# A change to a kernel

A Trainium2 kernel in Tile. Each change is traced through the code before it is run; then its result is given, and at the end why.

## The inputs

The reference program's inputs, by name, type and shape:

~~~text
x: float32 [16, 1024, 64]
adj: float32 [16, 1024, 1024]
nodemask: bool [16, 1024]
L0_gnn_t: float32 []
L0_gnn_W1: float32 [128, 64]
L0_gnn_b1: float32 [64]
L0_gnn_W2: float32 [64, 64]
L0_gnn_b2: float32 [64]
L0_gnn_E1: float32 [128, 64]
L0_gnn_be1: float32 [64]
L0_gnn_E2: float32 [64, 1]
L0_gnn_be2: float32 [1]
L1_gnn_W1: float32 [64, 128]
L1_gnn_b1: float32 [128]
L1_gnn_W2: float32 [128, 64]
L1_gnn_b2: float32 [64]
~~~

## The kernel

This version passes the check below. Parts that the changes do not touch are left out, as marked.

~~~python
import functools
from contextlib import ExitStack
import numpy as np
import concourse.bass as bass
import concourse.tile as tile
from concourse import mybir
from concourse.ap import dram_disjoint_views
from concourse._compat import with_exitstack
F32 = mybir.dt.float32
F16 = mybir.dt.float16
BF16 = mybir.dt.bfloat16
I32 = mybir.dt.int32
# ... lines 13 to 19 left out
P = 128
N = 1024
NT = N // P
C = 64
H1 = 128
Q = 32
S = 32
CG = 4
WB = 11
NW = 3
HALF = 512
EPS = 1e-5
TAU_WEIGHTS = (0.25, 0.5, 0.25)
_CONSTS = {}
# ... lines 34 to 41 left out
def constants():
    p = np.arange(P)[:, None]
    m = np.arange(P)[None, :]
    same = p // Q == m // Q
# ... lines 46 to 61 left out
    sel = np.broadcast_to(N * (k == t) + 1.0 * (k == NT + t), (P, NT, P))
    put("sel", sel.reshape(P, NT * P))
    return out
OVERHEAD = 145.0
def merge_exchange(n):
    layers = []
    top = 1 << max(0, (n - 1).bit_length() - 1)
# ... lines 69 to 77 left out
    live, out = set(need), []
    for layer in reversed(layers):
        kept = [(a, b, a in live, b in live) for a, b in layer if a in live or b in live]
        for a, b, _, _ in kept:
# ... lines 82 to 86 left out
def grids(indices):
    left, out = set(indices), []
    while left:
# ... lines 90 to 110 left out
        _, n1, s1, m2, s2 = best
# ... lines 112 to 123 left out
    for kind in (("max", "min") if policy == 2 else ("min", "max")):
# ... lines 125 to 129 left out
    at = list(at)
# ... lines 131 to 143 left out
def network(n, inner):
# ... lines 145 to 149 left out
        for cost, at, ops in beam:
# ... lines 151 to 156 left out
    _, at, ops = min(beam, key=lambda v: v[0] + OVERHEAD * len(stretches(v[1], need)))
    return ops, stretches(at, need), len(need)
G = 4
ROWS = N + 1
W = C + 2
NX = N // 2 + W
BIG = 1e30
CAPS = {1: 14, 2: 10, 3: 8, 4: 7, 5: 6, 6: 5, 7: 3}
CLASSES = ((0, 8, 156, 16), (8, 8, 60, 16), (16, 16, 40, 8), (32, 32, 28, 4), (64, 64, 20, 2))
LIMITS = ((0, 156), (8, 60), (16, 40), (32, 28), (64, 20)) + tuple(
# ... lines 167 to 172 stand in the diff
class Board:
    def __init__(self):
        self.free = dict.fromkeys("VATGS", 0.0)
        self.written, self.read = {}, {}
        self.mark = 0.0
        self.moved = 0.0
        self.table = None
class Engine:
    def __init__(self, engine, key, board):
        self.engine, self.key, self.board = engine, key, board
# ... lines 183 to 250 left out
class Job:
    def __init__(self, gen, bias):
        self.gen, self.bias = gen, bias
        self.engine, self.gate, self.ready, self.over = "V", None, 0.0, False
def run_jobs(board, jobs):
    while not all(j.over for j in jobs):
# ... lines 257 to 265 left out
        before, board.mark = j.ready, 0.0
# ... lines 267 to 271 left out
        j.ready = board.mark
        engine, more = said if isinstance(said, tuple) else (said, None)
        if more is None and (engine or "V") != j.engine:
            j.ready += HOP
        j.engine = engine or "V"
# ... lines 277 to 282 left out
        for i in jobs:
            if i.gate and i.gate():
                i.gate = None
                i.ready = max(board.mark, before, i.ready)
def sparse(ctx, tc, x, adj, nodemask, w1a, b1a, w2a, b2a, w1b, b1b, w2b, b2b, consts, out,
           flag):
    nc = tc.nc
    B = x.shape[0]
    board = Board()
    V, A, T, GP, SY = (Engine(e, k, board) for e, k in zip(
        (nc.vector, nc.scalar, nc.tensor, nc.gpsimd, nc.sync), "VATGS"))
# ... lines 294 to 299 stand in the diff
        return psum.tile([P, N], F32, tag="bank2", name=name, bufs=1)
    ident = cp.tile([P, P], F32, name="s_ident")
    SY.dma_start(ident, consts[:, slice(*_CONSTS["ident"])])
# ... lines 303 to 323 stand in the diff
    def repeated(t, n):
        return t.unsqueeze(1).to_broadcast([C, n, C])
    four = cp.tile([4, 4], F16, name="s_four")
    V.tensor_copy(four, ident[:4, :4])
    half_ident = cp.tile([P, P], F32, name="s_half_ident")
# ... lines 329 to 339 stand in the diff
    SY.dma_start(w1b_sb, w1b)
    b1b_sb = cp.tile([H1, 1], F32, name="s_b1b")
    SY.dma_start(b1b_sb, b1b.rearrange("(c o) -> c o", o=1))
    w2b_sb = cp.tile([H1, C], F32, name="s_w2b")
# ... lines 344 to 350 stand in the diff
        V.tensor_copy(sel.rearrange("k t p -> k (t p)"), sel_f)
        off_diag = pool.tile([P, P], F16, name="off_diag")
        V.tensor_scalar(off_diag, ident, -1.0, 1.0, op0=ALU.mult, op1=ALU.add)
        V.tensor_tensor(desc[:, N - P:N], desc[:, N - P:N], off_diag, op=ALU.mult)
        mask_u8 = pool.tile([P, P], U8, name="mask_u8")
        SY.dma_start(mask_u8, nodemask.rearrange("b (t p) -> (b t) p", p=P))
# ... lines 357 to 360 left out
        V.memset(info, 0.0)
        V.tensor_copy(info[:, :, :, 1], pm[:, :P].rearrange("p (b t) -> p b t", t=NT))
        for t in range(NT):
            V.memset(info[:, :, t, 3], float(t * P))
        for b in range(B):
# ... lines 366 to 373 stand in the diff
    SY.dma_start(table.rearrange("(b n) w -> b n w", n=ROWS)[:, N, :], none)
    for b in range(G, B):
        A.dma_start(table[b * ROWS:b * ROWS + N, :].rearrange("(t p) w -> p t w", p=P), rows)
    tables = dram_disjoint_views(table, B // G)
    early = [dram.tile([ROWS, W], F32, name=f"early{b}") for b in range(G)]
    for t in early:
        SY.dma_start(t[N:ROWS, :], none[0:1, :])
    hub_scores = [dram.tile([B * n, NX], F32, name=f"hub_scores{c}")
                  for c, (_, n, _, _) in enumerate(CLASSES)]
    hub_infos = [dram.tile([B * n, HI], F32, name=f"hub_infos{c}")
                 for c, (_, n, _, _) in enumerate(CLASSES)]
    score_rows = [dram.tile([N, NX], F32, name=f"score_rows{b}") for b in range(B)]
    own_rows = [dram.tile([N, W], F32, name=f"own_rows{b}") for b in range(B)]
    writes = B * (NT - 1) + sum(B * n // P for _, n, _, _ in CLASSES)
    outs = iter(dram_disjoint_views(out, writes))
    def layernorm(pool, src, dst):
        K = src.shape[1]
        mean = pool.tile([P, K], F32, tag="ln_mean", name="ln_mean")
        V.tensor_reduce(mean, src, axis=AX.X, op=ALU.add)
        V.tensor_scalar(mean, mean, 1.0 / C, None, op0=ALU.mult)
        V.tensor_tensor(src, src, mean.unsqueeze(2).to_broadcast([P, K, C]), op=ALU.subtract)
# ... lines 395 to 398 left out
        V.tensor_reduce(var, dst, axis=AX.X, op=ALU.add)
# ... lines 400 to 404 left out
        y = pool.tile([P, K], F32, tag="ln_y", name="ln_y")
        V.reciprocal(y, e)
        V.tensor_tensor(e, y, y, op=ALU.mult)
        V.tensor_tensor(e, e, var, op=ALU.mult)
# ... lines 409 to 417 stand in the diff
                yield "S", lambda b=b: done["pre"] > b - 3
            inputs[b] = pool.tile([P, NT, C], F32, tag="x_sb", name="x_sb", bufs=3)
            if b:
                SY.dma_start(inputs[b], x[b].rearrange("(t p) c -> p t c", p=P))
            for t in range(NT):
                i = b * NT + t
                if i > 5:
                    yield "S", lambda i=i: min(done["score"], done["turn"] // 2 * 2) > i - 6
                tiles[i] = pool.tile([P, N], F32, tag="a_sb", name="a_sb", bufs=6)
# ... lines 427 to 430 left out
    def score_tiles(pool):
        for b in range(B):
            for t in range(NT):
                i = b * NT + t
                yield "V", lambda i=i: i in tiles and min(done["sign"], done["store"]) > i - 4
                yield "V", tiles[i]
                score = scores[i] = pool.tile([P, N], F16, tag="score", name="score", bufs=4)
                V.scalar_tensor_tensor(score, tiles[i], 0.0,
                                       desc[:, N - P - t * P:2 * N - P - t * P],
                                       op0=ALU.is_gt, op1=ALU.mult)
                done["score"] += 1
    def sign_tiles(pool):
        for i in range(B * NT):
            b, t = divmod(i, NT)
            yield "A", lambda i=i: done["score"] > i
            junk = pool.tile([P, N], BF16, tag="junk", name="junk")
            A.activation(junk, scores[i], AF.Sign, accum_out=counts[:, b, t:t + 1])
            done["sign"] += 1
    def store_tiles():
        for i in range(B * NT):
            b, t = divmod(i, NT)
            yield "S", lambda i=i: done["score"] > i
            SY.dma_start(score_rows[b][t * P:(t + 1) * P, :N // 2], scores[i].bitcast(F32))
            done["store"] += 1
    def turn_tiles(pool):
        for i in range(B * NT):
            first, hh = i // 2 * 2, i % 2
            yield "T", lambda i=i, first=first: first + 1 in tiles and done["message"] > i - 4
            yield "T", tiles[first + 1]
            aT = turned[i] = pool.tile([P, NT // 2, 2, P], F32, tag="aT", name="aT", bufs=4)
            pts = []
            for n in range(2):
                pt = bank("pt", "pt", 2)
                for kk in range(NT // 2):
                    jt = hh * (NT // 2) + kk
                    T.transpose(pt[:, kk * P:(kk + 1) * P],
                                tiles[first + n][:, jt * P:(jt + 1) * P], ident)
                pts.append(pt)
            yield "A"
            for n in range(2):
                A.copy(aT[:, :, n, :], pts[n].rearrange("p (a b) -> p a b", b=P))
            done["turn"] += 1
            yield "T", 0
    def message_tiles(pool):
        for b in range(B):
            for h in range(2):
                pn = bank("pn", "pn", 2)
                for k in range(NT // 2):
                    i = b * NT + h * (NT // 2) + k
                    yield "T", lambda i=i: done["turn"] > i
                    if k % 2 == 0:
                        for n in range(2):
                            T.transpose(pn[:C, (k + n) * P:(k + n + 1) * P],
                                        inputs[b][:, h * (NT // 2) + k + n, :], ident)
                    cols = slice(k // 2 * 2 * P, (k // 2 + 1) * 2 * P)
                    for kk in range(NT // 2):
                        jt = k % 2 * (NT // 2) + kk
                        T.matmul(pn[C:, cols], inputs[b][:, jt, :],
                                 turned[i][:, kk].rearrange("p n q -> p (n q)"),
                                 start=(jt == 0), stop=(jt == NT - 1))
                    done["message"] += 1
                if h == 0:
                    yield "A", lambda b=b: done["mlp"] >= b
                    nodes[b] = pool.tile([P, N], F32, tag="node", name="node")
                else:
                    yield "A"
                A.copy(nodes[b][:, h * HALF:(h + 1) * HALF], pn)
                nodes[b, h] = True
    def layer0(pool):
        for b in range(B):
            yield "T", lambda b=b: done["message"] >= (b + 1) * NT and (b, 1) in nodes
            node = nodes[b]
            pre = pool.tile([P, NT, C], F32, tag="pre", name="pre")
# ... lines 504 to 530 left out
            SY.dma_start(tables[b // G][b * ROWS:b * ROWS + N, :]
                         .rearrange("(t p) w -> p t w", p=P), rows)
            done["rows"] += 1
    def places(pool):
        for b in range(B):
            gi = b // G
            if b % G == 0:
                if gi > 3:
# ... lines 539 to 546 stand in the diff
            nkey = pool.tile([P, NT], F32, tag="nkey", name="nkey", bufs=2)
            V.scalar_tensor_tensor(nkey, m, -float(N), rev, op0=ALU.mult, op1=ALU.subtract)
            V.tensor_copy(info[:, b, :, 2], m)
            yield "A"
            krow = pool.tile([2 * NT, P], F16, tag="krow", name="krow", bufs=2)
# ... lines 552 to 557 left out
            place = pool.tile([P, NT], F32, tag="place", name="place", bufs=2)
# ... lines 559 to 574 left out
            turn4 = pool.tile([4, N], F16, tag="turn4", name="turn4")
# ... lines 576 to 579 left out
                T.matmul(pi[:, s * 4:s * 4 + 4], turn4[:, s * P:(s + 1) * P], four, start=True,
                         stop=True)
            yield "A"
# ... lines 583 to 629 stand in the diff
        V.scalar_tensor_tensor(gate, inf[:, 0:2, 2], 10.0, inf[:, 0:2, 1],
                               op0=ALU.is_gt, op1=ALU.mult)
        half = pool.tile([P, 2], I32, tag="half", name="half")
        V.tensor_scalar(half, inf[:, 0:2, 2], 1.0, None, op0=ALU.add)
        V.tensor_scalar(half, half, 1, None, op0=ALU.arith_shift_right)
        step = pool.tile([P, 2], F32, tag="step", name="step")
        V.tensor_tensor(step, half, gate, op=ALU.mult)
        at = pool.tile([P, 2, 2], F32, tag="at", name="at")
# ... lines 638 to 641 left out
        nb = pool.tile([P, N], F16, tag="nb", name="nb")
        V.tensor_scalar(nb, hub, 0.0, None, op0=ALU.is_gt)
        cnt = pool.tile([P, N], F16, tag="cnt", name="cnt")
        V.tensor_tensor_scan(cnt, nb, nb, 0.0, op0=ALU.add, op1=ALU.max)
        yield
# ... lines 647 to 654 stand in the diff
                                   op0=ALU.is_equal, op1=ALU.mult,
                                   accum_out=gone[:, 1, k:k + 1])
        for k in range(2):
            V.scalar_tensor_tensor(first, first, gone[:, 1, k:k + 1], first,
                                   op0=ALU.not_equal, op1=ALU.mult)
        removes = pool.tile([P, 2, 2], F32, tag="removes", name="removes", bufs=2)
        V.scalar_tensor_tensor(removes, gone, -1.0, top[:, 0:2].unsqueeze(2).to_broadcast([P, 2, 2]),
                               op0=ALU.mult, op1=ALU.add)
        places = [(mine, b * ROWS)] + ([(early[b], 0)] if b < G else [])
        at_row = pool.tile([P, 2, 2], I32, tag="at_row", name="at_row", bufs=2)
# ... lines 665 to 673 stand in the diff
                    out=where.rearrange("n (q k) -> (n q) k", k=2),
                    out_offset=bass.IndirectOffsetOnAxis(ap=at_row[:, n, s:s + 1], axis=0),
                    in_=removes[:, s, :], in_offset=None)
        yield
        has = pool.tile([P, 2, 2], F32, tag="has", name="has")
        V.tensor_scalar(has, gone, 0.0, None, op0=ALU.is_gt)
        own = grp.tile([P, 2], F32, tag=f"own{g}", name="own")
        V.tensor_tensor(own, has[:, :, 0], has[:, :, 1], op=ALU.add)
        hinf = pool.tile([P, HI], F32, tag="hinf", name="hinf", bufs=2)
        V.memset(hinf[:, 7:8], float(b * ROWS))
        V.memset(hinf[:, 8:], float(b * N))
        V.tensor_copy(hinf[:, 0:3], inf[:, 0, 0:3])
        V.tensor_copy(hinf[:, 3:4], own[:, 0:1])
        V.tensor_copy(hinf[:, 4:6], gone[:, 0, :])
# ... lines 688 to 701 stand in the diff
        full = [P, D, K, 2]
        hit = pool.tile(full, F32, tag="hit", name="hit")
        V.tensor_tensor(hit, X[:, :, :, C:], u["ids"].unsqueeze(1).unsqueeze(3).to_broadcast(full),
                        op=ALU.is_equal)
        fill = pool.tile([P, D, K], F32, tag="fill", name="fill")
        V.tensor_tensor(fill, hit[:, :, :, 0], hit[:, :, :, 1], op=ALU.add)
        V.tensor_scalar(fill, fill, BIG, None, op0=ALU.mult)
        last = pool.tile([P, K], F32, tag="last", name="last")
# ... lines 710 to 726 left out
        for d in range(1, D):
            for k in range(K):
                A.activation(X[:, d, k, :C], X[:, d, k, :C], AF.Identity, bias=fill[:, d, k:k + 1])
# ... lines 730 to 733 left out
        A.activation(near3, near3, AF.Relu, bias=1.0, scale=-1.0)
        u["sortable"] = True
        yield "V"
# ... lines 737 to 748 stand in the diff
            if n1 > 1:
                dims.append([s1 * inner, n1])
            if n2 > 1:
                dims.append([s2 * inner, n2])
            return bass.AP(tensor=t.tensor, offset=t.offset + a0 * inner,
                           ap=dims + [[1, inner]])
        for kind, sa, sb, d, so, (a0, n1, s1, n2, s2) in network(D, inner)[0]:
            to = a0 if kind == "min" else a0 + d
            V.tensor_tensor(wires(so, to, n1, s1, n2, s2), wires(sa, a0, n1, s1, n2, s2),
                            wires(sb, a0 + d, n1, s1, n2, s2),
                            op=ALU.min if kind == "min" else ALU.max)
            yield "V", 0
# ... lines 761 to 766 left out
    def finish(pool, u, tag, n):
        bufs, xs, wt = u["bufs"], u["xs"], u["wt"]
        _, D, K, _ = bufs[0].shape
        _, runs, need = network(D, K * W)
        yield from take(tag, "A")
        ps = bank("pa", tag, n)
        sums = ps[:, :K * C].rearrange("p (k c) -> p k c", c=C)
        wires = [bufs[i][:, d, :, :C] for d0, d1, i in runs for d in range(d0, d1)]
        T.matmul(sums, ident, xs, start=True, stop=False)
# ... lines 776 to 785 left out
        held[tag] = False
# ... lines 787 to 793 left out
        held[tag] = False
# ... lines 795 to 800 left out
        held[tag] = False
        yield from take(tag, "T")
        py = bank("py", tag, n)
        py3 = py[:, :K * C].rearrange("p (k c) -> p k c", c=C)
        T.matmul(py3, ones, repeated(b2b_sb, K), start=True, stop=False)
# ... lines 806 to 809 left out
        pre = pool.tile([P, K, C], F32, tag="pre1", name="pre1")
        V.tensor_tensor(pre, py3, u["mask"].unsqueeze(2).to_broadcast([P, K, C]), op=ALU.mult)
        held[tag] = False
        V.tensor_tensor(pre, pre, xs, op=ALU.add)
# ... lines 814 to 816 left out
        for k in range(K):
            GP.indirect_dma_start(
                out=next(outs).rearrange("b n c -> (b n) c"),
                out_offset=bass.IndirectOffsetOnAxis(ap=u["out_index"][k], axis=0),
                in_=y[:, k, :], in_offset=None)
    def hub_lists(pool, c, tiles, tag="hub_sc"):
        _, n, cap, graphs = CLASSES[c]
        K = len(tiles)
        hinf = pool.tile([P, K, HI], F32, tag="uhinf", name="uhinf", bufs=4)
        out_index = pool.tile([P, K], I32, tag="hout", name="hout", bufs=4)
        rounds = -(-cap // 8)
        index = pool.tile([P, K, rounds * 8], I32, tag="hub_ix", name="hub_ix")
        for k, tl in enumerate(tiles):
            rows = slice(tl * P, (tl + 1) * P)
            yield "S"
            sc = pool.tile([P, N], F16, tag=tag, name="hub_sc", bufs=1)
            SY.dma_start(sc.bitcast(F32), hub_scores[c][rows, :N // 2])
            SY.dma_start(hinf[:, k, :], hub_infos[c][rows, :])
            yield "V", sc
            ls = pool.tile([P, rounds * 8], F16, tag="hub_list", name="hub_list")
            for r in range(rounds):
                V.max(ls[:, r * 8:r * 8 + 8], sc)
                if r < rounds - 1:
                    V.match_replace(sc, ls[:, r * 8:r * 8 + 8], sc, 0.0)
                yield
            for q in range(2):
                V.scalar_tensor_tensor(ls, ls, hinf[:, k, 4 + q:5 + q], ls,
                                       op0=ALU.not_equal, op1=ALU.mult)
            lw = pool.tile([P, rounds * 8], F32, tag="hub_lw", name="hub_lw")
            V.tensor_scalar(lw, ls, -1.0, hinf[:, k, 6:7], op0=ALU.mult, op1=ALU.add)
            V.tensor_scalar(index[:, k], lw, float(N), hinf[:, k, 7:8], op0=ALU.min,
                            op1=ALU.add)
            V.tensor_tensor(out_index[:, k:k + 1], hinf[:, k, 0:1], hinf[:, k, 8:9], op=ALU.add)
        return dict(ids=hinf[:, :, 0], degree=hinf[:, :, 2], index=[index[:, k] for k in range(K)],
# ... lines 851 to 866 stand in the diff
            for d in range(1, D):
                GP.indirect_dma_start(out=X[:, d, k, :], out_offset=None, in_=src[k],
                                      in_offset=bass.IndirectOffsetOnAxis(
                                          ap=u["index"][k][:, d - 1:d], axis=0))
                n += 1
                if n % 3 == 0:
                    yield "G", 0
    def check_limits(pool):
        n = len(LIMITS)
        m = counts[:, :, :NT]
        many = pool.tile([P, n, B, NT], F32, tag="X0", name="many")
        for k, (_, most) in enumerate(LIMITS):
            V.tensor_scalar(many[:, k], m, float(most), None, op0=ALU.is_gt)
        sums = pool.tile([P, n, B], F32, name="sums")
        V.tensor_reduce(sums, many, axis=AX.X, op=ALU.add)
        total = bank("total", "pn", 2)
        full = pool.tile([P, P], F32, name="full")
        V.memset(full, 1.0)
        T.matmul(total[:, :n * B], full, sums.rearrange("p k b -> p (k b)"), start=True, stop=True)
        for k, (slots, _) in enumerate(LIMITS):
            V.tensor_scalar(sums[:, k, :], total[:, k * B:(k + 1) * B], float(slots), None,
                            op0=ALU.is_gt)
# ... lines 889 to 895 stand in the diff
    for gi in range(groups):
        for gs in ((0, 1), (2, 3)) if gi == 0 else ((0, 1, 2, 3),):
            for s in range(1, NT):
                parts = (gs[:2], gs[2:]) if s == 1 and len(gs) > 2 else (gs,)
                plan += [(gi, None, (s, part)) for part in parts]
                if gi == groups - 1 and s == 2:
                    plan += [(groups, 2, [tl]) for tl in range(B // CLASSES[2][3])]
        for c in (4, 3):
            per = G // CLASSES[c][3]
            plan.append((gi, c, [gi * per + k for k in range(per)]))
# ... lines 906 to 915 stand in the diff
        for n, i in enumerate(hubs):
            gi, c, what = plan[i]
            yield "S", lambda gi=gi: done["lists"] >= min((gi + 1) * G, B)
            if n > 1:
                yield "S", lambda n=n: done["fetch"] > hubs[n - 2]
            if n > 3:
                yield "S", lambda n=n: done["unit"] > hubs[n - 4]
            units[i] = yield from hub_lists(pool, c, what)
# ... lines 924 to 930 stand in the diff
            if i >= XBUFS:
                yield "G", lambda i=i: done["free"] > i - XBUFS
# ... lines 933 to 939 stand in the diff
            yield "V", lambda i=i: done["fetch"] > i
            if i > 3:
                yield "V", lambda i=i: done["unit"] > i - 4
            yield "V", units[i]["X"]
            yield from prepare(pool, units[i])
            done["prepare"] += 1
    def sorts(pool):
        for i in range(len(plan)):
            yield "V", lambda i=i: "sortable" in units.get(i, ())
# ... lines 949 to 955 stand in the diff
            yield "A", lambda i=i: min(done["sort"], done["prepare"]) > i
            def released():
                done["free"] += 1
# ... lines 959 to 986 stand in the diff
            fronts.close()
            late["pool"] = ctx.enter_context(tc.tile_pool(name="s_hubs", bufs=1))
# ... lines 989 to 1011 stand in the diff
    ctx: ExitStack,
    tc: tile.TileContext,
    x: bass.AP,
    adj: bass.AP,
    nodemask: bass.AP,
    w1a: bass.AP,
    b1a: bass.AP,
    w2a: bass.AP,
# ... lines 1020 to 1026 left out
):
    nc = tc.nc
    B = x.shape[0]
    V, A, T = nc.vector, nc.scalar, nc.tensor
    cp = ctx.enter_context(tc.tile_pool(name="cp", bufs=1))
    psum = ctx.enter_context(tc.tile_pool(name="psum", bufs=6, space=PSUM))
    psum_agg = ctx.enter_context(tc.tile_pool(name="psum_agg", bufs=1, space=PSUM))
    dram = ctx.enter_context(tc.tile_pool(name="dram", bufs=2, space=DRAM))
# ... lines 1035 to 1039 left out
    cf = cp.tile([P, _CONSTS["ids"][0]], F32, name="cf")
    nc.sync.dma_start(cf, consts[:, :_CONSTS["ids"][0]])
    def const(name, dtype):
        src = cf[:, slice(*_CONSTS[name])]
# ... lines 1044 to 1065 left out
    nc.gpsimd.iota(order, pattern=[[1, N]], base=0, channel_multiplier=0,
                   allow_small_or_imprecise_dtypes=True)
# ... lines 1068 to 1072 left out
    w1a_sb = cp.tile([C, 2, C], F32, name="w1a_sb")
    nc.sync.dma_start(w1a_sb, w1a.rearrange("(k c) h -> c k h", k=2))
    b1a_sb = cp.tile([C, 1], F32, name="b1a_sb")
    nc.sync.dma_start(b1a_sb, b1a.rearrange("(c o) -> c o", o=1))
    w2a_sb = cp.tile([C, C], F32, name="w2a_sb")
# ... lines 1078 to 1087 left out
    rows = B * NT
# ... lines 1089 to 1098 left out
        V.tensor_reduce(mean, src, axis=AX.X, op=ALU.add)
        V.tensor_scalar(mean, mean, 1.0 / C, None, op0=ALU.mult)
        xm = pool.tile([P, NT, C], F32, tag="ln_xm", name="ln_xm")
        V.tensor_tensor(xm, src, mean.unsqueeze(2).to_broadcast([P, NT, C]), op=ALU.subtract)
        sq = pool.tile([P, NT, C], F32, tag="ln_sq", name="ln_sq")
        V.tensor_tensor(sq, xm, xm, op=ALU.mult)
        var = pool.tile([P, NT], F32, tag="ln_var", name="ln_var")
        V.tensor_reduce(var, sq, axis=AX.X, op=ALU.add)
# ... lines 1107 to 1112 left out
        V.tensor_tensor(e, y, y, op=ALU.mult)
        V.tensor_tensor(e, e, var, op=ALU.mult)
        V.tensor_scalar(e, e, -0.5, 1.5, op0=ALU.mult, op1=ALU.add)
        V.tensor_tensor(y, y, e, op=ALU.mult)
        V.tensor_tensor(dst, xm, y.unsqueeze(2).to_broadcast([P, NT, C]), op=ALU.mult)
    def layer0(pool, b, x1, valid):
# ... lines 1119 to 1121 left out
        pre = pool.tile([P, NT, C], F32, tag="pre", name="pre", bufs=1)
# ... lines 1123 to 1137 left out
            at = pool.tile([P, 2], F32, tag="at", name="at")
# ... lines 1139 to 1194 left out
    def sort(pool, keys, rank):
        plan = list(stages())
        swaps = pool.tile([P, len(plan), HALF], F16, tag="swaps", name="swaps")
        cur = keys
        for k, (size, flip) in enumerate(plan):
            nxt = pool.tile([P, N], F32, tag="sorting", name="sorting", bufs=2)
            lo, hi = sides(cur, size, flip)
            nlo, nhi = sides(nxt, size, flip)
            sw = swaps[:, k, :].rearrange("p (n s) -> p n s", s=size // 2)
            V.tensor_tensor(sw, lo, hi, op=ALU.is_gt)
            V.tensor_tensor(nlo, lo, hi, op=ALU.min)
            V.tensor_tensor(nhi, lo, hi, op=ALU.max)
            cur = nxt
        back = order
        for k in range(len(plan) - 1, -1, -1):
            size, flip = plan[k]
            nxt = rank if k == 0 else pool.tile([P, N], F16, tag="ranking", name="ranking", bufs=2)
            lo, hi = sides(back, size, flip)
            nlo, nhi = sides(nxt, size, flip)
            move = pool.tile([P, HALF], F16, tag="move", name="move", bufs=2)
            mv = move.rearrange("p (n s) -> p n s", s=size // 2)
            V.tensor_tensor(mv, hi, lo, op=ALU.subtract)
            V.tensor_tensor(move, move, swaps[:, k, :], op=ALU.mult)
            V.tensor_tensor(nlo, lo, mv, op=ALU.add)
            V.tensor_tensor(nhi, hi, mv, op=ALU.subtract)
            back = nxt
        return cur
# ... lines 1222 to 1259 left out
        V.tensor_tensor(part_i, ones_i, rank_i, op=ALU.logical_shift_left)
# ... lines 1261 to 1282 left out
    def group_tables(pool, gg, bucket, word, parts):
        cs = slice(gg * CG, (gg + 1) * CG)
        full = [P, NT, CG, Q]
        tabs = pool.tile([P, 1 + NW, NT, P], BF16, tag="tabs", name="tabs")
        own = pool.tile([P, NT, P], BF16, tag="own", name="own")
# ... lines 1288 to 1292 left out
        V.tensor_tensor(own4, mine, every, op=ALU.is_equal)
# ... lines 1294 to 1297 left out
        full = [P, 3, CG, S]
# ... lines 1299 to 1313 left out
    def unit_values(pool, gg, h, tab, look, low, weight, agg, first, last):
# ... lines 1315 to 1327 left out
        for u in range(2):
            got = pool.tile([P, 1 + NW, 3, HALF], F16, tag="got", name="got")
            full = [P, 1 + NW, 3, HALF]
# ... lines 1331 to 1364 left out
    for pair in range(B // 2):
# ... lines 1366 to 1371 left out
        with tc.tile_pool(name=f"front{pair}", bufs=2) as pool:
# ... lines 1373 to 1376 left out
        with tc.tile_pool(name=f"sort{pair}", bufs=1) as pool:
            ranks(pool, x1, x1T, bucket, word, parts)
        agg = psum_agg.tile([P, 2, HALF], F32, tag="agg", name="agg")
        with tc.tile_pool(name=f"select{pair}", bufs=2) as pool, \
                tc.tile_pool(name=f"places{pair}", bufs=1) as one:
            units = [(s, g, h) for s in range(2) for g in range(C // CG) for h in range(2)]
# ... lines 1383 to 1401 left out
        with tc.tile_pool(name=f"back{pair}", bufs=2) as pool:
# ... lines 1403 to 1407 left out
                pre = pool.tile([P, NT, C], F32, tag="pre", name="pre")
# ... lines 1409 to 1437 left out
def kernel(**inputs):
# ... lines 1439 to 1442 left out
    for name in _INS + ["constants"]:
        a = constants() if name == "constants" else np.ascontiguousarray(inputs[name])
        arrays[f"in_{name}_dram"] = a
        args.append(nc.dram_tensor(f"in_{name}_dram", a.shape, mybir.dt.from_np(a.dtype),
                                   kind="ExternalInput").ap())
    args.append(nc.dram_tensor("out_0_dram", inputs["x"].shape, F32, kind="ExternalOutput").ap())
# ... lines 1449 to 1452 left out
~~~

## The check

Each version is built for the chip and then run in the instruction-level simulator with its race detector on. The run must end, and the outputs must be finite and agree with the reference within bounds. A version can fail by a data race, a semaphore race, a deadlock, NaN or inf, wrong values, a read of memory that it has not written, or a refusal by the build. The simulator fills memory that was never written with NaN and refuses most reads of bytes that still belong to an earlier tile. Tile gives a tile its slot at its first write; tiles of one tag take their slots in the order in which the code first writes them, while other ready work may be reordered; a deadlock over slots is found when the kernel is built.

## Change 1, to the kernel above

~~~diff
--- before.py
+++ after.py
@@ -167,6 +167,7 @@
     (s * P, CAPS[s]) for s in CAPS)
 LW = 18
 HI = 12
+LISTS = 3
 XBUFS = 4
 HOP = 1000
 LANDS = 1500
@@ -294,6 +295,8 @@
     cp = ctx.enter_context(tc.tile_pool(name="s_cp", bufs=1))
     psum = ctx.enter_context(tc.tile_pool(name="s_psum", bufs=2, space=PSUM))
     dram = ctx.enter_context(tc.tile_pool(name="s_dram", bufs=1, space=DRAM))
+    fronts = ExitStack()
+    fpool = fronts.enter_context(tc.tile_pool(name="s_front", bufs=1))
     def bank(name, tag="end", bufs=1):
         return psum.tile([P, HALF], F32, tag=tag, name=name, bufs=bufs)
     def bank2(name):
@@ -303,21 +306,21 @@
     ids = cp.tile([P, 2, NT], F32, name="s_ids")
     SY.dma_start(ids.rearrange("p a t -> p (a t)"), consts[:, slice(*_CONSTS["ids"])])
     node_id, rev = ids[:, 0], ids[:, 1]
-    sel = cp.tile([2 * NT, NT, P], F16, name="s_sel")
-    iota = cp.tile([P, N], F16, name="s_iota")
+    sel = fpool.tile([2 * NT, NT, P], F16, name="s_sel")
+    iota = fpool.tile([P, N], F16, name="s_iota")
     GP.iota(iota, pattern=[[1, N]], base=0, channel_multiplier=0,
             allow_small_or_imprecise_dtypes=True)
     dpos = cp.tile([P, 132], F32, name="s_dpos")
     GP.iota(dpos, pattern=[[1, 132]], base=0, channel_multiplier=0,
             allow_small_or_imprecise_dtypes=True)
-    desc = cp.tile([P, 2 * N - P], F16, name="s_desc")
+    desc = fpool.tile([P, 2 * N - P], F16, name="s_desc")
     GP.iota(desc, pattern=[[-1, 2 * N - P]], base=2 * N - P, channel_multiplier=0,
             allow_small_or_imprecise_dtypes=True)
     tau = cp.tile([P, 3], F32, name="s_tau")
     for k in range(3):
         V.memset(tau[:, k:k + 1], (k + 1) / 4)
     def bias_rows(name, b):
-        t = cp.tile([C, C], F32, name=name)
+        t = (fpool if name == "s_b2a" else cp).tile([C, C], F32, name=name)
         V.memset(t, 0.0)
         SY.dma_start(t[0:1], b.rearrange("(o c) -> o c", o=1))
         return t
@@ -329,11 +332,11 @@
     V.tensor_scalar(half_ident, ident, 0.5, None, op0=ALU.mult)
     ones = cp.tile([C, P], F32, name="s_ones")
     V.memset(ones, 1.0)
-    w1a_sb = cp.tile([2 * C, C], F32, name="s_w1a")
+    w1a_sb = fpool.tile([2 * C, C], F32, name="s_w1a")
     SY.dma_start(w1a_sb, w1a)
-    b1a_sb = cp.tile([C, 1], F32, name="s_b1a")
+    b1a_sb = fpool.tile([C, 1], F32, name="s_b1a")
     SY.dma_start(b1a_sb, b1a.rearrange("(c o) -> c o", o=1))
-    w2a_sb = cp.tile([C, C], F32, name="s_w2a")
+    w2a_sb = fpool.tile([C, C], F32, name="s_w2a")
     SY.dma_start(w2a_sb, w2a)
     b2a_sb = bias_rows("s_b2a", b2a)
     w1b_sb = cp.tile([C, H1], F32, name="s_w1b")
@@ -344,7 +347,7 @@
     SY.dma_start(w2b_sb, w2b)
     b2b_sb = bias_rows("s_b2b", b2b)
     counts = cp.tile([P, B, 2 * NT], F32, name="s_counts")
-    info = cp.tile([P, B, NT, 4], F16, name="s_info")
+    info = fpool.tile([P, B, NT, 4], F16, name="s_info")
     with tc.tile_pool(name="s_init", bufs=1) as pool:
         sel_f = pool.tile([2 * NT, NT * P], F32, name="sel_f")
         SY.dma_start(sel_f, consts[0:2 * NT, slice(*_CONSTS["sel"])])
@@ -366,8 +369,8 @@
             V.tensor_copy(info[:, b, :, 0], node_id)
             V.tensor_copy(counts[:, b, NT:], rev)
     table = dram.tile([B * ROWS, W], F32, name="table")
-    rows = cp.tile([P, NT, W], F32, name="s_rows")
-    none = cp.tile([B, W], F32, name="s_none")
+    rows = fpool.tile([P, NT, W], F32, name="s_rows")
+    none = fpool.tile([B, W], F32, name="s_none")
     V.memset(none, BIG)
     V.memset(none[:, C:], float(N))
     V.memset(rows, float(N))
@@ -409,9 +412,9 @@
         V.tensor_scalar(e, e, -0.5, 1.5, op0=ALU.mult, op1=ALU.add)
         V.tensor_tensor(y, y, e, op=ALU.mult)
         V.tensor_tensor(dst, src, y.unsqueeze(2).to_broadcast([P, K, C]), op=ALU.mult)
-    done = dict.fromkeys(("score", "turn", "message", "sign", "store", "mlp", "pre", "place", "lists",
+    done = dict.fromkeys(("score", "turn", "message", "sign", "store", "mlp", "pre", "place", "lists", "listed", "hub", "listing",
                           "rows", "fetch", "prepare", "sort", "free", "unit"), 0)
-    tiles, inputs, turned, scores, nodes = {}, {}, {}, {}, {}
+    tiles, inputs, turned, scores, nodes, whole = {}, {}, {}, {}, {}, {}
     def loads(pool):
         for b in range(B):
             if b > 2:
@@ -539,8 +542,8 @@
                     yield "V", lambda gi=gi: done["unit"] > group_end[gi - 4]
                 infs = grp.tile([P, G, NT, 4], F32, tag="infs", name="infs")
                 out_ids = grp.tile([P, G, NT], I32, tag="out_ids", name="out_ids")
-                ready[gi] = (infs, out_ids, [])
-            yield "T", lambda b=b: done["sign"] >= (b + 1) * NT and done["lists"] > b - 3
+                ready[gi] = (infs, out_ids, [], [])
+            yield "T", lambda b=b: done["sign"] >= (b + 1) * NT and done["lists"] > b - 4
             m = counts[:, b, :NT]
             pk = bank("pk", "small")
             T.transpose(pk[:2 * NT, :P], counts[:, b, :], ident)
@@ -583,47 +586,76 @@
             inf = infs[:, b % G]
             A.copy(inf.rearrange("p s k -> p (s k)"), pi[:, :4 * NT])
             yield "V"
-            ids = nodes[b, "ids"] = pool.tile([P, NT], I32, tag="slot_ids", name="slot_ids", bufs=3)
+            ids = grp.tile([P, NT], I32, tag=f"slot_ids{b % G}", name="slot_ids")
+            ready[gi][3].append(ids)
             V.tensor_copy(ids, inf[:, :, 0])
             V.tensor_scalar(out_ids[:, b % G], inf[:, :, 0], float(b * N), None, op0=ALU.add)
             done["place"] += 1
+    def permuted(pool, b, s, tag, bufs):
+        ps = whole[b, s] = pool.tile([P, NX], F32, tag=tag, name="permuted", bufs=bufs)
+        GP.indirect_dma_start(out=ps, out_offset=None, in_=score_rows[b],
+                              in_offset=bass.IndirectOffsetOnAxis(
+                                  ap=ready[b // G][3][b % G][:, s:s + 1], axis=0))
+    def head_fetches(pool):
+        for b in range(B):
+            yield "G", lambda b=b: (min(done["place"], done["rows"]) > b
+                                    and done["store"] >= (b + 1) * NT)
+            if b > 1:
+                yield "G", lambda b=b: done["hub"] > b - 2
+            permuted(pool, b, 1, "head1", 2)
+            yield "G", lambda b=b: done["hub"] >= b
+            permuted(pool, b, 0, "head0", 1)
+            yield "G", 0
+    def list_fetches(pool):
+        for n, (b, s) in enumerate(later):
+            if s == 2:
+                yield "G", lambda b=b: (done["lists"] > b
+                                        and (b < 2 * G or done["fetch"] > group_end[b // G - 2]))
+            if n >= LISTS:
+                yield "G", lambda n=n: done["listed"] > n - LISTS
+            permuted(pool, b, s, "permuted", LISTS)
+            yield "G", 0
+    def listed(pool, b, s, into):
+        yield "S", lambda: (b, s) in whole
+        yield "S", whole[b, s]
+        SY.dma_start(own_rows[b][s * P:(s + 1) * P, :], whole[b, s][:, N // 2:])
+        yield "V", whole[b, s]
+        scores = whole[b, s][:, :N // 2].bitcast(F16)
+        V.max(into[:, :8], scores)
+        if CAPS[s] > 8:
+            V.match_replace(scores, into[:, :8], scores, 0.0)
+            V.max(into[:, 8:16], scores)
+    def listing(pool):
+        for b, s in later:
+            if s == 2:
+                lists = pool.tile([P, NT - 2, LW - 2], F16, tag="lists", name="lists", bufs=2)
+                V.memset(lists[:, :, 8:], 0.0)
+            yield from listed(pool, b, s, lists[:, s - 2])
+            done["listed"] += 1
+            if s == NT - 1:
+                made = ready[b // G][2][b % G]
+                where = pool.tile([P, NT - 2, LW - 2], F32, tag="where", name="where")
+                full = [P, NT - 2, LW - 2]
+                V.scalar_tensor_tensor(where, lists, -1.0, made["top"][:, 2:].unsqueeze(2)
+                                       .to_broadcast(full), op0=ALU.mult, op1=ALU.add)
+                index = grp.tile(full, I32, tag=f"index{b % G}", name="index")
+                V.tensor_scalar(index, where, float(N), made["base"], op0=ALU.min, op1=ALU.add)
+                for t in range(2, NT):
+                    made[t] = index[:, t - 2]
+                done["listing"] += 1
     def neighbour_lists(pool, grp, b):
         g = b % G
-        infs, out_ids, made = ready[b // G]
+        infs, out_ids, made, _ = ready[b // G]
         inf = infs[:, g]
-        fetched = {}
-        def permuted(s):
-            ps = pool.tile([P, NX], F32, tag="hub" if s == 0 else "permuted", name="permuted",
-                           bufs=1 if s == 0 else 3)
-            GP.indirect_dma_start(out=ps, out_offset=None, in_=score_rows[b],
-                                  in_offset=bass.IndirectOffsetOnAxis(
-                                      ap=nodes[b, "ids"][:, s:s + 1], axis=0))
-            fetched[s] = ps[:, :N // 2].bitcast(F16)
-            whole[s] = ps
-        whole = {}
-        for s in (1, 0, 2, 3):
-            permuted(s)
-        hub = fetched[0]
-        lists = pool.tile([P, NT - 1, LW], F16, tag="lists", name="lists", bufs=2)
-        V.memset(lists[:, :, 9:], 0.0)
-        top = pool.tile([P, NT], F32, tag="top", name="top", bufs=2)
+        top = grp.tile([P, NT], F32, tag=f"top{g}", name="top")
         V.tensor_scalar(top, inf[:, :, 3], float(N), None, op0=ALU.add)
-        def listed(s):
-            yield "S", whole[s]
-            SY.dma_start(own_rows[b][s * P:(s + 1) * P, :], whole[s][:, N // 2:])
-            yield "V", whole[s]
-            mine_l = lists[:, s - 1, :]
-            V.max(mine_l[:, 1:9], fetched[s])
-            if CAPS[s] > 8:
-                V.match_replace(fetched[s], mine_l[:, 1:9], fetched[s], 0.0)
-                V.max(mine_l[:, 9:17], fetched[s])
-            if 3 < s + 3 < NT:
-                yield "G", 0
-                permuted(s + 3)
-        yield from listed(1)
-        yield "S", whole[0]
+        list1 = pool.tile([P, LW - 2], F16, tag="list1", name="list1", bufs=2)
+        yield from listed(pool, b, 1, list1)
+        yield "S", lambda: (b, 0) in whole
+        yield "S", whole[b, 0]
+        hub = whole[b, 0][:, :N // 2].bitcast(F16)
         for c, (first, n, _, _) in enumerate(CLASSES):
-            SY.dma_start(hub_scores[c][b * n:(b + 1) * n, :], whole[0][first:first + n, :])
+            SY.dma_start(hub_scores[c][b * n:(b + 1) * n, :], whole[b, 0][first:first + n, :])
         mine = tables[b // G]
         yield
         gate = pool.tile([P, 2], F32, tag="gate", name="gate")
@@ -647,8 +679,9 @@
         for k in range(2):
             V.scalar_tensor_tensor(nb, cnt, at[:, k, 0:1], hub, op0=ALU.is_equal, op1=ALU.mult,
                                    accum_out=gone[:, 0, k:k + 1])
+        done["hub"] += 1
         yield
-        first = lists[:, 0, 1:CAPS[1] + 1]
+        first = list1[:, :CAPS[1]]
         picked = pool.tile([P, CAPS[1]], F16, tag="picked", name="picked")
         for k in range(2):
             V.scalar_tensor_tensor(picked, iota[:, 1:CAPS[1] + 1], at[:, k, 1:2], first,
@@ -665,9 +698,7 @@
         for n, (_, base) in enumerate(places):
             V.tensor_scalar(at_row[:, n], inf[:, 0:2, 0], float(W // 2),
                             float(base * (W // 2) + C // 2), op0=ALU.mult, op1=ALU.add)
-        for s in range(2, NT):
-            yield from listed(s)
-        yield "G", lambda: done["rows"] > b
+        yield "G"
         for n, (where, _) in reversed(list(enumerate(places))):
             for s in range(2):
                 GP.indirect_dma_start(
@@ -688,14 +719,12 @@
         V.tensor_copy(hinf[:, 6:7], top[:, 0:1])
         for c, (first_slot, n, _, _) in enumerate(CLASSES):
             SY.dma_start(hub_infos[c][b * n:(b + 1) * n, :], hinf[first_slot:first_slot + n, :])
-        index = grp.tile([P, NT - 1, LW - 1], I32, tag=f"index{g}", name="index")
-        where = pool.tile([P, NT - 1, LW - 1], F32, tag="where", name="where")
-        V.scalar_tensor_tensor(where, lists[:, :, 1:], -1.0,
-                               top[:, 1:].unsqueeze(2).to_broadcast([P, NT - 1, LW - 1]),
-                               op0=ALU.mult, op1=ALU.add)
+        index = grp.tile([P, LW - 2], I32, tag=f"first{g}", name="index")
+        where = pool.tile([P, LW - 2], F32, tag="where1", name="where")
+        V.tensor_scalar(where, list1, -1.0, top[:, 1:2], op0=ALU.mult, op1=ALU.add)
         base = float(places[-1][1])
         V.tensor_scalar(index, where, float(N), base, op0=ALU.min, op1=ALU.add)
-        made.append((index, own))
+        made.append({1: index, "own": own, "top": top, "base": base})
     def prepare(pool, u):
         X = u["X"]
         _, D, K, _ = X.shape
@@ -737,12 +766,11 @@
         wt = u["wt"] = pool.tile([P, K, need], F32, tag="wt", name="wt", bufs=4)
         V.tensor_tensor(wt, near[:, :, 0], near[:, :, 2], op=ALU.add)
         V.scalar_tensor_tensor(wt, wt, 0.5, near[:, :, 1], op0=ALU.mult, op1=ALU.add)
-    def sort(pool, u, tag, n):
+    def sort(u):
         X = u["X"]
         _, D, K, _ = X.shape
         inner = K * W
-        Y = pool.tile([P, D, K, W], F32, tag=tag, name="Y", bufs=n)
-        bufs = u["bufs"] = [X, Y]
+        bufs = u["bufs"] = [X, u["Y"]]
         def wires(i, a0, n1, s1, n2, s2):
             t = bufs[i]
             dims = [t.ap[0]]
@@ -851,16 +879,15 @@
                     owns=[(k, hinf[:, k, 3:4]) for k in range(K)], mask=hinf[:, :, 1],
                     own_rows=[hub_scores[c][tl * P:(tl + 1) * P, N // 2:] for tl in tiles],
                     out_index=[out_index[:, k:k + 1] for k in range(K)], D=cap + 1)
-    def slot_lists(gi, s, gs, infs, out_ids, made):
+    def slot_lists(gi, s, gs, infs, out_ids, made, _):
         sl = slice(gs[0], gs[-1] + 1)
-        owns = [(k, made[g][1][:, 1:2]) for k, g in enumerate(gs)] if s == 1 else []
+        owns = [(k, made[g]["own"][:, 1:2]) for k, g in enumerate(gs)] if s == 1 else []
         return dict(ids=infs[:, sl, s, 0], degree=infs[:, sl, s, 2], owns=owns, D=CAPS[s] + 1,
-                    index=[made[g][0][:, s - 1] for g in gs],
+                    index=[made[g][s] for g in gs],
                     own_rows=[own_rows[gi * G + g][s * P:(s + 1) * P, :] for g in gs],
                     mask=infs[:, sl, s, 1], out_index=[out_ids[:, g, s:s + 1] for g in gs])
-    def fetch(pool, u, src, tag, bufs):
-        D, K = u["D"], len(u["index"])
-        u["X"] = X = pool.tile([P, D, K, W], F32, tag=tag, name="X", bufs=bufs)
+    def fetch_rows(u, src):
+        X, D, K = u["X"], u["D"], len(u["index"])
         n = 0
         for k in range(K):
             SY.dma_start(X[:, 0, k, :], u["own_rows"][k])
@@ -889,7 +916,7 @@
         worst = pool.tile([P, 1], F32, name="worst")
         V.tensor_reduce(worst, sums.rearrange("p k b -> p (k b)"), axis=AX.X, op=ALU.max)
         V.tensor_copy(flag, worst[0:1, :])
-    grp = ctx.enter_context(tc.tile_pool(name="s_grp", bufs=4))
+    grp = ctx.enter_context(tc.tile_pool(name="s_grp", bufs=4, side="right"))
     groups = B // G
     ready, held = {}, {"end": False, "pn": False}
     plan = []
@@ -906,10 +933,11 @@
     hubs = [i for i, p in enumerate(plan) if p[1] is not None]
     units = {}
     group_end = [max(i for i, p in enumerate(plan) if p[0] == gi) for gi in range(groups)]
+    later = [(b, s) for b in range(B) for s in range(2, NT)]
     late = {}
     def front_outs(pool):
         for b in range(B):
-            yield "G", lambda b=b: min(done["place"], done["rows"]) > b and done["store"] >= (b + 1) * NT
+            yield "V", lambda b=b: done["place"] > b
             yield from neighbour_lists(pool, grp, b)
             done["lists"] += 1
     def hub_units(pool):
@@ -924,7 +952,8 @@
     def fetches(pool):
         for i, (gi, c, what) in enumerate(plan):
             if c is None:
-                yield "G", lambda last=gi * G + what[1][-1]: done["lists"] > last
+                kind, last = "lists" if what[0] == 1 else "listing", gi * G + what[1][-1]
+                yield "G", lambda kind=kind, last=last: done[kind] > last
                 units[i] = slot_lists(gi, *what, *ready[gi])
             else:
                 yield "G", lambda i=i: i in units
@@ -933,7 +962,9 @@
             src = [tables[gi] if gi < groups else table] * G
             if c is None and gi == 0:
                 src = [early[g] for g in what[1]]
-            yield from fetch(pool, units[i], src, "X", XBUFS)
+            u = units[i]
+            u["X"] = pool.tile([P, u["D"], len(u["index"]), W], F32, tag="X", name="X", bufs=XBUFS)
+            yield from fetch_rows(u, src)
             done["fetch"] += 1
     def preparations(pool):
         for i in range(len(plan)):
@@ -949,7 +980,8 @@
             if i > 1:
                 yield "V", lambda i=i: done["free"] > i - 2
             yield "V", units[i]["X"]
-            yield from sort(pool, units[i], "Y", 2)
+            units[i]["Y"] = pool.tile(list(units[i]["X"].shape), F32, tag="Y", name="Y", bufs=2)
+            yield from sort(units[i])
             done["sort"] += 1
     def ends(pool):
         for i in range(len(plan)):
@@ -959,28 +991,39 @@
             units[i]["released"] = released
             yield from finish(pool, units[i], "end", 1)
             done["unit"] += 1
-    def great_hubs(body):
+    def great_fetches():
         yield "S", lambda: "pool" in late
         pool = late["pool"]
         check_limits(pool)
         for c in (1, 0):
-            u = yield from hub_lists(pool, c, [0], "Y0")
-            yield "G"
-            yield from fetch(pool, u, [table], "X0", 1)
+            late[c] = yield from hub_lists(pool, c, [0], "great_sc")
+        for c in (1, 0):
+            u, D = late[c], CLASSES[c][2] + 1
+            yield "G", 0
+            if c:
+                pair = pool.tile([P, 2, D, 1, W], F32, tag="Y0", name="pair")
+                u["X"], u["Y"] = pair[:, 0], pair[:, 1]
+            else:
+                u["X"] = pool.tile([P, D, 1, W], F32, tag="X0", name="X")
+            yield from fetch_rows(u, [table])
+            late["fetched"] = c
+    def great_units():
+        for c in (1, 0):
+            yield "V", lambda c=c: late.get("fetched", 2) <= c
+            pool, u = late["pool"], late[c]
             yield "V", u["X"]
             yield from prepare(pool, u)
             yield "V", u["X"]
+            late["sorting"] = c
             if c == 0:
-                late["sorting"] = True
-            yield from sort(pool, u, "Y0", 1)
-            late.pop("sorting", None)
+                u["Y"] = pool.tile(list(u["X"].shape), F32, tag="Y0", name="Y")
+            yield from sort(u)
+            late.pop("sorting")
             u["released"] = lambda: None
             yield from finish(pool, u, "pn", 2)
     with tc.manual_schedule(engines={getattr(mybir.EngineType, e) for e in
                                      ("DVE", "Activation", "PE", "Pool", "SP")}):
         pool = ctx.enter_context(tc.tile_pool(name="s_body", bufs=2, side="right"))
-        fronts = ExitStack()
-        fpool = fronts.enter_context(tc.tile_pool(name="s_front", bufs=1))
         def all_fronts_out():
             yield from front_outs(fpool)
             yield "V", lambda: done["rows"] == B
@@ -989,23 +1032,27 @@
         def great_bias(engine):
             if engine == "G":
                 return -700
-            return 1000 if "sorting" in late else -500
+            return 1000 if late.get("sorting") == 0 else -500
         run_jobs(board, [
             Job(ends(pool), -2000),
             Job(preparations(pool), -1000),
             Job(loads(fpool), 0),
-            Job(score_tiles(fpool), -1500),
-            Job(sign_tiles(fpool), -1500),
-            Job(store_tiles(), -1500),
-            Job(places(fpool), -1500),
-            Job(turn_tiles(fpool), -1500),
-            Job(message_tiles(fpool), -1500),
-            Job(layer0(fpool), -1500),
-            Job(all_fronts_out(), -1500),
+            Job(score_tiles(fpool), lambda e: -300 if e == 'V' else -1500),
+            Job(sign_tiles(fpool), lambda e: -300 if e == 'V' else -1500),
+            Job(store_tiles(), lambda e: -300 if e == 'V' else -1500),
+            Job(places(fpool), lambda e: -300 if e == 'V' else -1500),
+            Job(turn_tiles(fpool), lambda e: -300 if e == 'V' else -1500),
+            Job(head_fetches(fpool), lambda e: -300 if e == 'V' else -1500),
+            Job(list_fetches(pool), -300),
+            Job(listing(pool), -300),
+            Job(message_tiles(fpool), lambda e: -300 if e == 'V' else -1500),
+            Job(layer0(fpool), lambda e: -300 if e == 'V' else -1500),
+            Job(all_fronts_out(), lambda e: -300 if e == 'V' else -1500),
             Job(hub_units(pool), -500),
             Job(fetches(pool), 0),
             Job(sorts(pool), 0),
-            Job(great_hubs(pool), great_bias),
+            Job(great_fetches(), lambda e: -700),
+            Job(great_units(), great_bias),
         ])
 @with_exitstack
 def general(
~~~

### Trace

1. Hunks in order.
 - `LISTS = 3` is new.
 - `s_front` opens right after `dram` instead of before the jobs. `sel`, `iota`, `desc`, `s_b2a`, `w1a`, `b1a`, `w2a`, `info`, `rows` and `none` move into it.
 - `done` gains `listed`, `hub` and `listing`; `whole` becomes shared.
 - `ready[gi]` has four entries, and the `places` gate goes from `b - 3` to `b - 4`.
 - `slot_ids` moves to `grp`. `permuted`, `head_fetches`, `list_fetches`, `listed` and `listing` are new, with tags `head1`, `head0`, `permuted`, `lists`, `where` and `index{g}`.
 - `neighbour_lists` keeps only slots 0 and 1, with `list1`, `first{g}`, `top{g}` and a dict in `made`.
 - `sort` takes its buffer from `u["Y"]`; `fetch` becomes `fetch_rows`.
 - `grp` goes to the right side.
 - `great_hubs` splits into `great_fetches` and `great_units`, with tags `great_sc`, `Y0` and `X0`.
 - Job biases change.

2. Pool order. Left holds `cp`, then `s_front`, with `s_init` opened and closed above it. Right holds `grp`, then `s_body`. `fronts.close()` releases the top of the left stack, then `s_hubs` opens there. Is a moved tile read after the close? `iota` is read in `neighbour_lists`, `desc` in `score_tiles`, `rows` in `layer0`, `info` and `sel` on the front side. `counts`, read by `check_limits`, stays in `cp`, as do `ones`, `b2b_sb` and `dpos`. No printed late read of a moved tile is seen.

3. Slot 0 and 1 fetches, b = 0, 1, 2. `head_fetches` gates on place, rows and store, then writes `head1` (2 slots) and `head0` (1 slot). At b = 2 it needs `hub > 0`, so graph 0 has finished its last printed read of `hub`, the `nb` loop before `done["hub"] += 1`. Its `head1` slot was read by `listed(…, 1, list1)` earlier. `head0` of b waits `hub >= b`. No ring is visible: `neighbour_lists` b waits only for `whole[b, 1]` and `whole[b, 0]`, which need hub ≥ b.

4. Does `hub` reading `whole[b, 0][:, :N // 2]` see written bytes? `store_tiles` writes the left 512 columns and the row job writes the rest; the head gate covers both with `done["rows"] > b` and the store count. The removed wait `yield "G", lambda: done["rows"] > b` before the scatters is thereby implied, since `whole[b, 1]` exists only after that gate.

5. Lists. `lists` is [P, 6, 16] in F16. The memset covers columns 8..15, `V.max` fills 0..7, and for caps above 8 the second max fills 8..15. For s = 2, cap 10: `made[2] = index[:, 0]`, of which 10 columns are read. For s = 7: `index[:, 5]`, cap 3. `list1` needs 14 of 16, and both halves are written because CAPS[1] = 14 > 8. `fetches` waits `listing` for s ≥ 2 and `lists` for s = 1, so every key exists when `slot_lists` reads it. `*ready[gi]` gives four values against `infs, out_ids, made, _`, which matches.

6. Reuse of `permuted`, 3 slots: at n = 3 `listed > 0`, so the slot's readers (own-row DMA, max, match_replace, max) are already traced. `grp` reuse of `index{g}` has 4 slots; b ≥ 8 waits for group `gi - 2`'s fetches. That closes.

7. Great hubs. Formerly each class ran lists, fetch, prepare, sort, finish before the next class began. Now `for c in (1, 0): late[c] = yield from hub_lists(pool, c, [0], "great_sc")` makes both lists first, and only then come the gathers. Are both classes' products live in separate slots? `hinf` has `bufs=4` and `hout` has `bufs=4`. But `index = pool.tile([P, K, rounds * 8], I32, tag="hub_ix", name="hub_ix")` names no `bufs`, so the pool's default holds, and the pool is `tc.tile_pool(name="s_hubs", bufs=1)`. One slot.

8. Run it. Class 1: cap 60, rounds 8, index [P, 1, 64]. `V.tensor_scalar(index[:, k], …)` takes the only `hub_ix` slot. `late[1]["index"]` points to it and no gather has been traced. Class 0: cap 156, rounds 20, index [P, 1, 160]. Its `V.tensor_scalar` is the first write of the second `hub_ix` tile, so it needs the slot released by every accessor of the class 1 index. Those accessors include all 60 gathers of `fetch_rows(late[1])` on GP, traced after this V instruction.

9. Can it still move? The V queue has fixed order under `manual_schedule` with DVE and Pool among its engines, so V stands at the class 0 index write until gather 60 completes. GP must reach gather 60 without anything from V beyond that point. The gathers themselves read the class 1 index, written earlier, and write `pair` in `Y0`, a first use. So alone they would drain.

10. They are not alone. `yield "G", 0` precedes the fetch, and `fetch_rows` yields `"G", 0` after every third gather, twenty times for class 1. At each, `run_jobs` may take another job. `fetches` puts gathers of ordinary units on GP, and each new `X` is one of `XBUFS = 4`, reused once `done["free"] > i - XBUFS`. That count is a trace-time gate: the releasing instructions of unit i - 4 may have been traced after the blocked V write. Their sort is V `tensor_tensor` work, and finish reads V's results.

11. Follow one case. V holds [class 0 index write, prepare and sort of unit j, …]. GP holds [great gathers 1–3, …, gathers of unit j + 4, …, great gathers up to 60]. The gather of unit j + 4 waits for unit j's `X` slot, hence for V's sort of j, hence for the class 0 index write, hence for great gather 60, which sits behind it on GP. A ring. The window is sixty indirect DMAs long, while the last group's slots 1 to 7 and hub units still run, because `late["pool"]` is set when the fronts are out and the listings continue. The bias of -700 against 0 favours the great gathers, but it is only an offset; the selection lines of `run_jobs` are left out, so the interleaving is probable, not proved.

12. Remaining great parts. `hub_list` and `hub_lw` are consumed inside each list call, so one slot serves. `Y0` goes from `pair` (2·61·66·4 = 32208 bytes) to class 0's Y (157·66·4 = 41448); the latter is traced after class 1's finish, so all readers precede it. `X0` passes from `many`, read only by the reduce, to class 0's X. `late.get("fetched", 2) <= c` holds at 1 for c = 1 and only at 0 for c = 0. `great_sc` is loaded, drained and reloaded in order.

13. Weighing. Data, indices and front-side gates close on the printed lines. The open fault is the single `hub_ix` slot, whose second writer on V precedes the first tile's readers on GP in trace order, with ordinary gathers that depend on V likely between them. A slot deadlock is found at build, before any value is computed. The forecast is a deadlock; a pass needs that no V-dependent GP work fall between the class 0 index write and class 1's last gather.

Verdict before the run: it deadlocks (chance of passing: 20 in 100).

### Result

The version deadlocked.

~~~text
DeadlockException: Deadlock detected!
Tile hub_sc_10083 (needed by I-10084, InstDMACopy from kernel.py::250) is waiting for a slot of tag 'hub_sc' (without tag= or offset=, a tile's tag is its name) of pool 's_body' (bufs=1); all of that tag's slots are held by hub_sc_9845.
Tile hub_ix_9805 (needed by I-10046, InstTensorScalarPtr from kernel.py::250) is waiting for a slot of tag 'hub_ix' (without tag= or offset=, a tile's tag is its name) of pool 's_hubs' (bufs=1); all of that tag's slots are held by hub_ix_9663.
If the tiles on a line above must be live at the same time, raise bufs= for their tag or give some of them another tag.
  line 1496, in kernel: with tile.TileContext(nc) as tc:
~~~

## Trying a fix

Steps 7 to 11 found it: hub_ix_9805, needed by I-10046, is class 0's index waiting behind class 1's hub_ix_9663 in s_hubs (bufs=1). The hub_sc_10083 line likely follows from stalled V. Both indices are live together, so hub_ix needs two slots, as s_body already gives it.

~~~diff
--- before.py
+++ after.py
@@ -854,5 +854,5 @@
         out_index = pool.tile([P, K], I32, tag="hout", name="hout", bufs=4)
         rounds = -(-cap // 8)
-        index = pool.tile([P, K, rounds * 8], I32, tag="hub_ix", name="hub_ix")
+        index = pool.tile([P, K, rounds * 8], I32, tag="hub_ix", name="hub_ix", bufs=2)
         for k, tl in enumerate(tiles):
             rows = slice(tl * P, (tl + 1) * P)
~~~

Class 0's index takes a fresh slot, so V no longer waits for class 1's gathers; hinf and hout already have four slots, and hub_list and hub_lw end inside each call. The new slot adds 640 bytes per partition in s_hubs, and s_body is unchanged. The risks are that space total, whose other terms are partly left out, and a second fault hidden behind this deadlock. Neither shows on the printed lines, so a pass is likely. Chance of passing: 84 in 100.

The patched version passed the check.

The run confirms that a second `hub_ix` slot removes the deadlock and that `s_hubs` holds it. It does not show which work closed the ring, and the patched version was not run on a chip. The patch cures the fault for the check and keeps both lists ahead of the gathers, at a cost of 640 bytes per partition. A tag per class for the index should also serve; the `tag` that `hub_lists` takes names only the score tile. That the `hub_sc` line follows from the stalled V remains likely.

## Why change 1 failed

A tile's slot is given at its first write, by the stated check, and a new tile of a full tag waits for the readers of the old one, even readers that the code writes later. A queue in fixed order can then close the wait into a ring.

Before the change `great_hubs` fetched each class right after its lists, so class 1's readers preceded class 0's index write.

On a chip. The build stops while the instructions are being ordered, so no program exists and nothing reaches a chip.

The trace in hindsight. The forecast was right and its cause is the real one. Steps 7 and 8 decided it, and they hold: one `hub_ix` slot, both lists before any gather. Recounted: 8 and 20 rounds, 64 and 160 entries, 60 gathers, twenty yields, 32208 and 41448 bytes all hold.

Step 11's return leg, a unit's gather waiting for an `X` slot, is a guess resting on the left-out selection lines of `run_jobs`. The message instead shows a `hub_sc` load waiting, work of SP, a queue the trace did not follow, and lists no wait for `X`. Step 9 leaves out that `fetch_rows` first writes `pair` by `SY.dma_start(X[:, 0, k, :], u["own_rows"][k])`. The slot that the waiting `hub_sc` load needs is freed by reads on V, so the ring may close through SP; the order of those instructions is not printed, so this is an inference. Step 4's account of the row job also rests on left-out lines.

The runs settle that a ring through the `hub_ix` slot closes and that a second slot opens it, not that it runs through `X`. The trace named no second fault, and the patched version showed none.

To carry over. When a loop that made and consumed one item at a time is split so that all items are made first, count the slots of every tile that passes from the first loop to the second, including those that name no `bufs`. Then check whether the second write must wait for readers that are traced only after it.
